# A change to a kernel

A Trainium2 kernel in Tile for eight cores. Each change is traced through the code before it is run; then its result is given, and at the end why.

## The inputs

From the reference program:

~~~python
kernel_name = 'mk_seq_postln_d2_jaxref_r8_37ae21'
~~~

The reference program's inputs, by name, type and shape, before any split over the cores:

~~~text
L0_attn_x: bfloat16 [4, 1024, 128]
L0_attn_t: bfloat16 [512, 128]
L0_ffn_w_shared_in: bfloat16 [128, 256]
L0_ffn_w_shared_out: bfloat16 [128, 128]
L0_ffn_w1_shared: bfloat16 [128, 256]
L0_ffn_w2: bfloat16 [8, 128, 128]
L0_ffn_w_gate: bfloat16 [128, 8]
L0_ffn_gate_bias: bfloat16 [8]
L1_attn_phazor: bfloat16 [128, 2]
L1_attn_phazor_init: bfloat16 [128, 2]
L1_attn_last_conv_re: bfloat16 [128]
L1_attn_last_conv_im: bfloat16 [128]
L1_ffn_w_shared_in: bfloat16 [128, 256]
L1_ffn_w_shared_out: bfloat16 [128, 128]
L1_ffn_w1_shared: bfloat16 [128, 256]
L1_ffn_w2: bfloat16 [8, 128, 128]
L1_ffn_w_gate: bfloat16 [128, 8]
L1_ffn_gate_bias: bfloat16 [8]
~~~

## The kernel

This version passes the check below.

~~~python
import concourse.bass as bass
from concourse import mybir
from concourse.replica_groups import get_dma_mask_from_physical, logical_to_physical_core_id, PhysicalAddress
bf16 = mybir.dt.bfloat16
f16 = mybir.dt.float16
f32 = mybir.dt.float32
Alu = mybir.AluOpType
Act = mybir.ActivationFunctionType
X_AX = mybir.AxisListType.X
SH = ("core_a", "core_b", "hbm")
EPS = 1e-5
def input_shard_spec():
    return {"L0_attn_x": (None, None, SH), "L0_attn_t": (None, SH)}
def kernel(tc, ins, outs):
    from contextlib import ExitStack
    with ExitStack() as st:
        _body(tc, ins, outs, st)
def _body(tc, ins, outs, st):
    nc = tc.nc
    out = outs[0]
    V, A, Gp, PE = nc.vector, nc.scalar, nc.gpsimd, nc.tensor
    cst = st.enter_context(tc.sbuf_pool(name="cst", bufs=1))
    wk = st.enter_context(tc.sbuf_pool(name="wk", bufs=2))
    dr = st.enter_context(tc.tile_pool(name="dr", bufs=1, space=bass.MemoryType.DRAM))
    ps = st.enter_context(tc.psum_pool(name="ps", bufs=1))
    def bank(name, tag, bufs, dt=f32):
        return ps.tile([128, 512], dt, name=name, tag=tag, bufs=bufs)
    def big(name):
        return bank(name, "big", 3)
    def acc_bank(name):
        return bank(name, "acc", 4)
    def tr_bank(name, dt=f32):
        return bank(name, "tr", 1, dt)
    def warm(dst, n):
        for _ in range(n):
            PE.matmul(dst, ident[:], wsrc, start=True, stop=True)
    st.enter_context(
        tc.manual_schedule(
            engines={mybir.EngineType.PE, mybir.EngineType.Activation, mybir.EngineType.DVE, mybir.EngineType.Pool}
        )
    )
    x_in, t_in = ins["L0_attn_x"], ins["L0_attn_t"]
    X = cst.tile([128, 4, 8, 16], bf16, name="X")
    TT = cst.tile([128, 640, 16], bf16, name="TT")
    tpad = dr.tile([256, 16], bf16, name="tpad")
    zt = cst.tile([128, 16], bf16, name="zt")
    praw = cst.tile([128, 6], bf16, name="praw")
    V.memset(zt[:], 0.0)
    def skew_ap(base, row0, nrows):
        a = base[row0 : row0 + 1, :]
        return bass.AP(a.tensor, a.offset, [[16, 64], [1, nrows * 16]])
    def flat(t):
        return t.rearrange("p u c -> p (u c)")
    W = []
    for L in ("L0_ffn", "L1_ffn"):
        d = {}
        d["win"] = cst.tile([128, 256], bf16, name=L + "win")
        d["w1"] = cst.tile([128, 256], bf16, name=L + "w1")
        d["wout"] = cst.tile([128, 128], bf16, name=L + "wout")
        d["w2"] = cst.tile([128, 8, 128], bf16, name=L + "w2")
        d["wg"] = cst.tile([128, 8], bf16, name=L + "wg")
        d["gb"] = cst.tile([1, 8], bf16, name=L + "gb")
        W.append(d)
    def load_small(q, L, d):
        q.dma_start(out=d["wg"][:], in_=ins[L + "_w_gate"][:, :])
        q.dma_start(out=d["w1"][:], in_=ins[L + "_w1_shared"][:, :])
        q.dma_start(out=d["win"][:], in_=ins[L + "_w_shared_in"][:, :])
        q.dma_start(out=d["gb"][:], in_=ins[L + "_gate_bias"][:].unsqueeze(0))
        q.dma_start(out=d["wout"][:], in_=ins[L + "_w_shared_out"][:, :])
    def load_w2(q, L, d):
        q.dma_start(out=d["w2"][:], in_=ins[L + "_w2"][:, :, :].rearrange("e h c -> h e c"))
    nc.sync.dma_start(out=X[:].rearrange("p b i c -> p (b i) c"), in_=x_in[:, :, :].rearrange("b (i j) c -> j (b i) c", j=128))
    nc.scalar.dma_start(out=tpad[192:256, :], in_=t_in[0:64, :])
    nc.sync.dma_start(out=flat(TT[0:64, 128:320, :]), in_=skew_ap(t_in, 1, 192))
    nc.scalar.dma_start(out=tpad[64:192, :], in_=zt[:])
    nc.sync.dma_start(out=flat(TT[0:64, 320:448, :]), in_=skew_ap(t_in, 193, 128))
    nc.scalar.dma_start(out=praw[:, 0:2], in_=ins["L1_attn_phazor"][:, :])
    nc.sync.dma_start(out=flat(TT[0:64, 448:576, :]), in_=skew_ap(t_in, 321, 128))
    nc.scalar.dma_start(out=tpad[0:64, :], in_=t_in[448:512, :])
    nc.sync.dma_start(out=flat(TT[0:64, 64:128, :]), in_=skew_ap(tpad, 129, 64))
    nc.sync.dma_start(out=flat(TT[0:64, 576:640, :]), in_=skew_ap(tpad, 1, 64))
    load_w2(nc.sync, "L0_ffn", W[0])
    load_small(nc.sync, "L0_ffn", W[0])
    nc.sync.dma_start(out=praw[:, 2:4], in_=ins["L1_attn_phazor_init"][:, :])
    nc.sync.dma_start(out=praw[:, 4:5], in_=ins["L1_attn_last_conv_re"][:].unsqueeze(1))
    nc.sync.dma_start(out=praw[:, 5:6], in_=ins["L1_attn_last_conv_im"][:].unsqueeze(1))
    flip = cst.tile([128, 128], bf16, name="flip")
    identb = cst.tile([128, 128], bf16, name="identb")
    ident = cst.tile([128, 128], f16, name="ident")
    wsrc = X[:].rearrange("p b i c -> p (b i c)")[:, 0:224]
    eps = cst.tile([128, 1], f32, name="eps")
    nhalf = cst.tile([128, 2], f32, name="nhalf")
    half = cst.tile([128, 1], f32, name="half")
    ones = cst.tile([1, 128], bf16, name="ones")
    iota = cst.tile([128, 512], f32, name="iota")
    scr = cst.tile([128, 1], f32, name="scr")
    for t, base, step in ((flip, -127, 1), (identb, 0, -1)):
        Gp.memset(t[:], 0.0)
        Gp.affine_select(
            out=t[:], in_=t[:], compare_op=Alu.not_equal, fill=1.0, base=base, pattern=[[step, 128]], channel_multiplier=1
        )
    Gp.memset(nhalf[:], -0.5)
    Gp.memset(half[:], 0.5)
    Gp.memset(eps[:], EPS)
    Gp.memset(ones[:], 1.0)
    A.activation(out=scr[:], in_=zt[:, 0:1], func=Act.Exp)
    a2s = cst.tile([128, 8, 64], f16, name="a2s")
    a2d = cst.tile([128, 8, 4, 16], f16, name="a2d")
    Kall = cst.tile([128, 8, 2], f32, name="Kall")
    Ks = cst.tile([128, 2], f32, name="Ks")
    x4 = cst.tile([128, 4, 128], bf16, name="x4")
    fin = cst.tile([128, 8, 4, 128], bf16, name="fin")
    cc = st.enter_context(tc.collective(replica_groups=[list(range(8))], shared_outs=[a2d[:], Kall[:], fin[:]], sems=6))
    s_a2a, s_k, *s_f = cc.sems
    Gp.tensor_copy(ident[:], identb[:])
    Gp.iota(iota[:], pattern=[[1, 512]], base=0, channel_multiplier=0, allow_small_or_imprecise_dtypes=True)
    sel = cst.tile([128, 8, 9], f32, name="sel")
    Gp.memset(sel[:], 0.0)
    for q in range(8):
        c = q - 1 if q % 2 else 8
        Gp.memset(sel[:, q, c : c + 1], 1.0)
    pf = cst.tile([128, 6], f32, name="pf")
    sm = cst.tile([128, 48], f32, name="sm")
    UB = cst.tile([128, 3, 17], f32, name="UB")
    UA = cst.tile([128, 3, 33], f32, name="UA")
    rt = cst.tile([128, 512], f32, name="rt")
    tmp = cst.tile([128, 2, 16], f32, name="tmp")
    msel = cst.tile([128, 9], f32, name="msel")
    def col(i, n=1):
        return sm[:, i : i + n]
    def stt(o, a, s, b, op0=Alu.mult, op1=Alu.add):
        return V.scalar_tensor_tensor(out=o, in0=a, scalar=s, in1=b, op0=op0, op1=op1)
    def ts(o, a, s, op=Alu.mult):
        return V.tensor_scalar(out=o, in0=a, scalar1=s, scalar2=None, op0=op)
    def table_head():
        V.tensor_copy(pf[:, 0:2], praw[:, 0:2])
        V.memset(UB[:, 0:3, 0:1], 0.0)
        V.tensor_mul(col(8, 2), pf[:, 0:2], pf[:, 0:2])
        V.memset(UA[:, 0:3, 0:1], 0.0)
        V.tensor_add(col(0), col(8), col(9))
        V.memset(UB[:, 1, 0:1], 1.0)
        V.memset(UA[:, 1, 0:1], 1.0)
        Gp.tensor_tensor(out=col(1), in0=col(0), in1=half[:], op=Alu.pow)
    def table_base1():
        ts(col(3), col(1), -1.0)
        V.reciprocal(col(2), col(1))
        A.activation(out=col(6), in_=col(1), func=Act.Exp, scale=-1.0)
        A.activation(out=rt[:], in_=iota[:], func=Act.Exp, scale=col(3))
        A.activation(out=scr[:], in_=zt[:, 0:1], func=Act.Silu)
    def table_base2():
        ts(UB[:, 1:3, 1], pf[:, 0:2], col(2))
    def power_step(P, k):
        ts(tmp[:, :, 0:k], P[:, 1:3, 1 : k + 1], P[:, 1, k : k + 1])
        h = (k + 1) // 2
        ts(P[:, 0, k - h + 1 : k + 1], P[:, 2, k - h + 1 : k + 1], -1.0)
        stt(P[:, 1:3, k + 1 : 2 * k + 1], P[:, 0:2, 1 : k + 1], P[:, 2, k : k + 1], tmp[:, :, 0:k])
    XF = cst.tile([128, 4, 8, 16], bf16, name="XF")
    pxf = tr_bank("pxf")
    PE.matmul(pxf[:], flip[:], X[:].rearrange("p b i c -> p b (i c)"), start=True, stop=True)
    pc = acc_bank("pc")
    PE.matmul(
        pc[:].rearrange("p (c f) -> p f c", c=16),
        identb[:],
        X[:].rearrange("p b i c -> p (b i) c"),
        start=True,
        stop=False,
        skip_group_check=True,
    )
    def conv_copy(d):
        hi = 128 * d + 128 if d < 4 else 576
        V.tensor_copy(flat(TT[64:128, 128 * d : hi, :]), flat(TT[0:64, 128 * d + 64 : hi + 64, :]))
    def conv_mm(d, last=False):
        for c in range(16):
            PE.matmul(
                pc[:].rearrange("p (c b i) -> p c b i", c=16, b=4)[:, c, :, d:8],
                TT[:, 128 * d : 128 + 128 * d, c],
                XF[:, :, 0 : 8 - d, c],
                start=False,
                stop=(last and c == 15),
                skip_group_check=True,
            )
    V.memset(TT[0:64, 0:64, :], 0.0)
    V.memset(TT[64:128, 576:640, :], 0.0)
    pid = nc.vector.partition_id()
    V.tensor_copy(msel[:], sel[:, bass.ds(pid, 1), :].rearrange("p a b -> p (a b)"))
    xfv = XF[:].rearrange("p b i c -> p (b i c)")
    V.tensor_copy(xfv, pxf[:])
    conv_copy(1)
    conv_mm(1)
    conv_copy(2)
    conv_mm(2)
    table_head()
    conv_copy(3)
    conv_mm(3)
    table_base1()
    table_base2()
    conv_copy(0)
    conv_mm(0)
    power_step(UB, 1)
    conv_copy(4)
    conv_mm(4, True)
    power_step(UB, 2)
    power_step(UB, 4)
    power_step(UB, 8)
    V.tensor_copy(UA[:, 1:3, 1], UB[:, 1:3, 16])
    ts(UB[:, 0, 9:17], UB[:, 2, 9:17], -1.0)
    pcv = pc[:].rearrange("p (c f) -> p f c", c=16)
    a2v = a2s[:].rearrange("p h (i c) -> p (h i) c", c=16)
    A.copy(a2v, pcv)
    inc = cc.remote_dma_broadcast_einops(
        a2d[:].rearrange("p q i c -> p q (i c)"), a2s[:], remote_sem=s_a2a, rearrange="R p S f -> S p R f"
    )
    cc.wait_inc(s_a2a, inc, acquire=[a2d[:]])
    for nm in ("w2", "wg", "w1", "win", "gb", "wout"):
        t = W[1][nm]
        Gp.memset(t[:, 0, 0:1] if nm == "w2" else t[:, 0:1], 0.0)
    load_w2(nc.sync, "L1_ffn", W[1])
    load_small(nc.sync, "L1_ffn", W[1])
    for k in (1, 2, 4):
        power_step(UA, k)
    CS = cst.tile([128, 2, 512], f16, name="CS")
    PQ = cst.tile([128, 2, 512], f16, name="PQ")
    E = cst.tile([128, 2, 512], f16, name="E")
    M = cst.tile([128, 2, 2, 256], f32, name="M")
    def table_half(h):
        def v(t):
            return t.rearrange("p k (a b) -> p k a b", b=16)
        tk = slice(256 * h, 256 * h + 256)
        ar, ai = (UA[:, k, 16 * h : 16 * h + 16].unsqueeze(2).to_broadcast([128, 16, 16]) for k in (1, 2))
        for k in range(2):
            br, bi = (UB[:, k + q, 0:16].unsqueeze(1).to_broadcast([128, 16, 16]) for q in (1, 0))
            Gp.tensor_mul(v(M[:, 0])[:, k], ar, br)
            Gp.tensor_mul(v(M[:, 1])[:, k], ai, bi)
            Gp.tensor_add(CS[:, k, tk], M[:, 0, k, :], M[:, 1, k, :])
    def table_e(k):
        Gp.tensor_mul(E[:, k, :], CS[:, k, :], rt[:])
    phr, phim = pf[:, 2:3], pf[:, 3:4]
    Dg = cst.tile([128, 3, 128], f16, name="Dg")
    def table_k():
        Gp.tensor_copy(KM[:, 0, 0:2], Ak)
        Gp.tensor_scalar(out=KM[:, 1, 0:1], in0=Ak[:, 1:2], scalar1=-1.0, scalar2=None, op0=Alu.mult)
        Gp.tensor_copy(KM[:, 1, 1:2], Ak[:, 0:1])
        Gp.tensor_copy(KT[:, 0, 2:3], Bk[:, 0:1])
        Gp.tensor_scalar(out=KT[:, 1, 2:3], in0=Bk[:, 1:2], scalar1=-1.0, scalar2=None, op0=Alu.mult)
        Gp.tensor_scalar(out=ll[:, 1:2], in0=ll[:, 1:2], scalar1=-1.0, scalar2=None, op0=Alu.mult)
        Gp.tensor_tensor(out=KP[:, :, 8], in0=ll, in1=msel[:, 8:9].to_broadcast([128, 2]), op=Alu.mult)
    def table_pq():
        for k, (x, y) in enumerate(((0, 2), (1, 0))):
            q = big("pq")
            PE.matmul(q[:], Dg[:, 0, :], CS[:, k, :], start=True, stop=False)
            PE.matmul(q[:], Dg[:, 1 if k else 2, :], CS[:, 1 - k, :], start=False, stop=True)
            A.copy(PQ[:, k, :], q[:])
    lam, ll, l512, t512, Ak, Bk = col(12, 3), col(16, 2), col(20, 3), col(24, 3), col(28, 2), col(30, 2)
    KM = cst.tile([128, 2, 3], f32, name="KM")
    KT = cst.tile([128, 2, 3], f32, name="KT")
    KP = cst.tile([128, 2, 9], f32, name="KP")
    K = cst.tile([128, 2], f32, name="K")
    def cmul(o, p, wr, wi, t):
        return [lambda: ts(col(t, 2), p[:, 1:3], wr), lambda: stt(o, p[:, 0:2], wi, col(t, 2))]
    def ua_steps():
        q = []
        for k in (8, 16):
            a, b, c = (slice(1, k + 1), slice(k // 2 + 1, k + 1), slice(k + 1, 2 * k + 1))
            q += [
                lambda k=k, a=a: ts(tmp[:, :, 0:k], UA[:, 1:3, a], UA[:, 1, k : k + 1]),
                lambda b=b: ts(UA[:, 0, b], UA[:, 2, b], -1.0),
                lambda k=k, a=a, c=c: stt(UA[:, 1:3, c], UA[:, 0:2, a], UA[:, 2, k : k + 1], tmp[:, :, 0:k]),
            ]
        return q + [lambda: ts(UA[:, 0, 17:33], UA[:, 2, 17:33], -1.0)]
    fill = [
        *ua_steps()[0:3],
        lambda: V.tensor_copy(pf[:, 2:6], praw[:, 2:6]),
        lambda: ts(lam, UB[:, 0:3, 1], col(6)),
        *ua_steps()[3:],
        *cmul(ll, lam, pf[:, 4:5], pf[:, 5:6], 34),
        lambda: ts(t512, UA[:, 0:3, 32], col(6)),
        lambda: ts(l512, t512, rt[:, 511:512]),
        *cmul(Ak, t512, phr, phim, 36),
        *cmul(Bk, l512, ll[:, 0:1], ll[:, 1:2], 38),
    ]
    def gap(n=1):
        for _ in range(n):
            if fill:
                fill.pop(0)()
    class Stats:
        def __init__(self, views, sq=False):
            self.views, self.n, self.sq = views, len(views), sq
            self.mv = wk.tile([128, 2, 2], f32, name="mv", tag="mv", bufs=6)
            self.rs = wk.tile([128, 2], f32, name="rs", tag="rs", bufs=6)
            self.ve = wk.tile([128, 2], f32, name="ve", tag="ve", bufs=6)
            self.bs = []
        def bn(self):
            for v in self.views:
                bs = wk.tile([128, 6], f32, name="bs", tag="bs", bufs=8)
                V.bn_stats(out=bs[:], in_=v)
                self.bs.append(bs)
        def ag(self):
            for i, bs in enumerate(self.bs):
                V.bn_aggr(out=self.mv[:, i, :], in_=bs[:])
        def fin(self):
            n = self.n
            if self.sq:
                A.activation(out=self.ve[:, 0:n], in_=self.mv[:, 0:n, 1], func=Act.Sqrt, bias=eps[:])
                return
            ts(self.ve[:, 0:n], self.mv[:, 0:n, 1], EPS, Alu.add)
            Gp.tensor_tensor(out=self.rs[:, 0:n], in0=self.ve[:, 0:n], in1=nhalf[:, 0:n], op=Alu.pow)
        def rec(self):
            if self.sq:
                V.reciprocal(self.rs[:, 0 : self.n], self.ve[:, 0 : self.n])
        def __getitem__(self, i):
            if i >= self.n:
                raise IndexError
            return self.views[i], self.mv[:, i, 0:1], self.rs[:, i : i + 1]
    def ln_stats(views):
        a, b = Stats(views[0:2]), Stats(views[2:4])
        a.bn()
        gap()
        a.ag()
        gap()
        a.fin()
        b.bn()
        gap()
        b.ag()
        gap()
        b.fin()
        return a, b
    def ln_norm(s, o, on_act=False):
        v, m, r = s
        if on_act:
            nb = wk.tile([128, 1], f32, name="nb", tag="nb", bufs=5)
            stt(nb[:], m, -1.0, r, op1=Alu.mult)
            A.activation(out=o, in_=v, func=Act.Identity, scale=r, bias=nb[:])
        else:
            V.tensor_scalar(out=o, in0=v, scalar1=m, scalar2=r, op0=Alu.subtract, op1=Alu.mult)
    def tr_tile():
        b = tr_bank("tr")
        return b[:, 0:256].bitcast(f16), b[:, 288:512]
    def tr_half(xn, h, pt):
        for i in (2 * h, 2 * h + 1):
            PE.transpose(pt[:, 128 * i : 128 * i + 128], xn[:, i, :], ident[:])
    def transpose_half(xn, xT, h, pt):
        tk = slice(256 * h, 256 * h + 256)
        tr_half(xn, h, pt)
        A.copy(xT[:, tk], pt[:, tk])
    def tiles(t):
        return [t[:, i, :] for i in range(4)]
    class Ffn:
        def __init__(self, xn, xT, w):
            self.xn, self.xT, self.w = xn, xT, w
            self.hs, self.p, self.g = [], [], []
            self.acc, self.zs, self.zw = [None] * 4, [None] * 4, [None] * 4
        def up_mm(self, p, h, c):
            tk = slice(256 * h, 256 * h + 256)
            for k, nm in enumerate(("w1", "win")):
                PE.matmul(p[:, 256 * k : 256 * k + 256], self.w[nm][:, c : c + 128], self.xT[:, tk], start=True, stop=True)
        def bias(self):
            pl = acc_bank("pl")[:, 0:16].rearrange("p (i e) -> p i e", e=8)
            PE.matmul(
                pl, ones[:], self.w["gb"][:].unsqueeze(1).to_broadcast([1, 2, 8]), start=True, stop=False, skip_group_check=True
            )
            return pl
        def up_a(self, h, pl):
            pa = big("pa")
            self.up_mm(pa, h, 0)
            for i in range(2):
                PE.matmul(
                    pl[:, i, :],
                    self.xT[:, 256 * h + 128 * i : 256 * h + 128 * i + 128],
                    self.w["wg"][:],
                    start=False,
                    stop=True,
                    skip_group_check=True,
                )
            sg = wk.tile([128, 512], f16, name="sg", tag="sg")
            A.activation(out=sg[:], in_=pa[:], func=Act.Silu)
            self.p.append([sg, pl])
        def up_b(self, h):
            pb = acc_bank("pb")
            self.up_mm(pb, h, 128)
            self.p[h].append(pb)
        def gate(self, h):
            hd = wk.tile([128, 2, 256], f16, name="hd", tag="hd")
            sg, _, pb = self.p[h]
            V.tensor_tensor(out=hd[:].rearrange("p k t -> p (k t)"), in0=pb[:], in1=sg[:], op=Alu.mult)
            self.hs.append(hd)
        def route(self, h):
            def g(name, n=8, dt=f32):
                return wk.tile([128, 2, n], dt, name=name, tag=name, bufs=3)
            m8, D, Th, dn, Ex, Mk, Wm = (g(n) for n in ("m8", "D", "Th", "dn", "Ex", "Mk", "Wm"))
            sx, rx, wd = g("sx", 1), g("rx", 1), g("wd", 8, f16)
            self.g.append(wd)
            pl, b2 = self.p[h][1], [128, 2, 8]
            first = [
                lambda: V.max(out=m8[:, 0, :], in_=pl[:, 0, :]),
                lambda: V.max(out=m8[:, 1, :], in_=pl[:, 1, :]),
                lambda: V.tensor_tensor(out=D[:], in0=pl, in1=m8[:, :, 0:1].to_broadcast(b2), op=Alu.subtract),
                lambda: V.tensor_tensor(out=Mk[:], in0=pl, in1=m8[:, :, 1:2].to_broadcast(b2), op=Alu.is_ge),
            ]
            def tanh():
                A.activation(out=Th[:], in_=D[:], func=Act.Tanh, scale=0.5)
            second = [
                lambda: V.tensor_scalar(out=dn[:], in0=Th[:], scalar1=-1.0, scalar2=1.0, op0=Alu.mult, op1=Alu.add),
                lambda: V.reciprocal(dn[:], dn[:]),
                lambda: stt(Ex[:], Th[:], 1.0, dn[:], op0=Alu.add, op1=Alu.mult),
                lambda: V.tensor_reduce(out=sx[:, :, 0], in_=Ex[:], axis=X_AX, op=Alu.add),
                lambda: V.tensor_tensor(out=Wm[:], in0=Ex[:], in1=Mk[:], op=Alu.mult),
                lambda: V.reciprocal(rx[:], sx[:]),
                lambda: V.tensor_tensor(out=wd[:], in0=Wm[:], in1=rx[:].to_broadcast(b2), op=Alu.mult),
            ]
            return first, tanh, second
        def down(self, i, direct=()):
            h, j = divmod(i, 2)
            self.zs[i] = []
            for k in range(2):
                zs = wk.tile([128, 128, 4], bf16, name="zs", tag="zs", bufs=8)
                z = big("z")
                PE.matmul(
                    z[:], self.hs[h][:, 0, 128 * j : 128 * j + 128], self.w["w2"][:, 4 * k : 4 * k + 4, :], start=True, stop=True
                )
                zv = z[:].rearrange("p (e c) -> p e c", e=4)
                if k in direct:
                    self.zs[i].append(zv.rearrange("p e c -> p c e"))
                else:
                    A.copy(zs[:].rearrange("p c e -> p e c"), zv)
                    self.zs[i].append(zs[:])
            self.zw[i] = [None, None]
        def weigh(self, i, k, eng=V):
            zw = wk.tile([128, 128, 4], bf16, name="zw", tag="zw", bufs=8)
            wd = self.g[i // 2][:, i % 2, 4 * k : 4 * k + 4]
            eng.tensor_tensor(
                out=zw[:], in0=self.zs[i][k], in1=wd.unsqueeze(1).to_broadcast([128, 128, 4]), op=Alu.mult
            )
            self.zw[i][k] = zw
        def summ(self, i):
            h, j = divmod(i, 2)
            a = acc_bank("acc")[:, 0:128]
            PE.matmul(a, self.hs[h][:, 1, 128 * j : 128 * j + 128], self.w["wout"][:], start=True, stop=False)
            PE.matmul(a, ident[:], self.xn[:, i, :], start=False, stop=False)
            for e in range(8):
                PE.matmul(a, ident[:], self.zw[i][e // 4][:, :, e % 4], start=False, stop=(e == 7))
            self.acc[i] = a
    def zip_emit(a, b):
        a, b = list(a), list(b)
        while a or b:
            for q in (a, b):
                if q:
                    q.pop(0)()
                else:
                    gap()
    def ffn_mid(f, xn, xT, sA, sB, tr):
        pt, wr = tr
        pl = f.bias()
        for i in range(2):
            ln_norm(sA[i], xn[:, i, :])
        transpose_half(xn, xT, 0, pt)
        f.up_a(0, pl)
        for i in range(2):
            ln_norm(sB[i], xn[:, 2 + i, :])
        gap(4)
        tr_half(xn, 1, pt)
        f.up_b(0)
        ra, ta, sa = f.route(0)
        ra[0]()
        ra[1]()
        V.tensor_copy(xT[:, 256:512], pt[:, 256:512])
        ra[2]()
        ra[3]()
        ta()
        gap()
        f.gate(0)
        f.up_a(1, f.bias())
        f.up_b(1)
        f.down(0)
        rb, tb, sb = f.route(1)
        zip_emit(sa, rb)
        tb()
        f.gate(1)
        for i in range(1, 4):
            f.down(i)
        return sb
    def ffn_back(f, sb, xo, wr, sq=False, mid=lambda: None):
        st_ = [None] * 4
        def weigh(i, k):
            f.weigh(i, k)
        if sq:
            A.activation(out=scr[:], in_=eps[:], func=Act.Sqrt)
        def acc(i):
            f.summ(i)
            st_[i] = Stats([f.acc[i]], sq)
        weigh(0, 0)
        sb[0]()
        weigh(0, 1)
        acc(0)
        sb[1]()
        weigh(1, 0)
        sb[2]()
        weigh(1, 1)
        acc(1)
        for u in sb[3:]:
            u()
            gap()
        st_[0].bn()
        weigh(2, 0)
        st_[0].ag()
        gap()
        st_[0].fin()
        weigh(2, 1)
        acc(2)
        st_[1].bn()
        weigh(3, 0)
        st_[1].ag()
        gap()
        st_[1].fin()
        weigh(3, 1)
        acc(3)
        st_[0].rec()
        ln_norm(st_[0][0], xo[0], True)
        st_[2].bn()
        gap()
        st_[2].ag()
        st_[1].rec()
        ln_norm(st_[1][0], xo[1], True)
        mid()
        st_[2].fin()
        st_[3].bn()
        gap()
        st_[3].ag()
        gap()
        st_[3].fin()
        st_[2].rec()
        ln_norm(st_[2][0], xo[2], False)
        return st_[3]
    x1 = cst.tile([128, 4, 128], f16, name="x1")
    x1T = cst.tile([128, 512], f16, name="x1T")
    x2 = cst.tile([128, 4, 128], f16, name="x2")
    x2T = cst.tile([128, 512], f16, name="x2T")
    def q3(t):
        return t.rearrange("p (q c) -> p q c", c=16)
    a2v = [a2d[:, :, i, :] for i in range(4)]
    tr = tr_tile()
    warm(tr[1], 28)
    f = Ffn(x1, x1T, W[0])
    sA, sB = ln_stats(a2v)
    table_half(0)
    sb = ffn_mid(f, x1, x1T, sA, sB, tr)
    table_half(1)
    tr2 = []
    def mid():
        tr2.extend(tr_tile())
        transpose_half(x2, x2T, 0, tr2[0])
        warm(tr2[1], 2)
    s3 = ffn_back(f, sb, tiles(x2), tr[1], False, mid)
    pt, wr = tr2
    AA = cst.tile([128, 2, 512], f16, name="AA")
    G = cst.tile([128, 2, 512], f16, name="G")
    Y = cst.tile([128, 2, 512], f16, name="Y")
    def rotate(h):
        tk = slice(256 * h, 256 * h + 256)
        V.tensor_tensor(out=AA[:, :, tk], in0=CS[:, :, tk], in1=x2T[:, tk].unsqueeze(1).to_broadcast([128, 2, 256]), op=Alu.mult)
    def scan(h, k):
        tk = slice(256 * h, 256 * h + 256)
        V.tensor_tensor_scan(
            out=G[:, k, tk],
            data0=col(6).to_broadcast([128, 256]),
            data1=AA[:, k, tk],
            initial=(G[:, k, 255:256] if h else 0.0),
            op0=Alu.mult,
            op1=Alu.add,
        )
    def back(h):
        tk = slice(256 * h, 256 * h + 256)
        V.tensor_mul(Y[:, :, tk], G[:, :, tk], PQ[:, :, tk])
    for k, c in enumerate((phr, phim)):
        A.activation(out=Dg[:, k, :], in_=ident[:], func=Act.Copy, scale=c)
    A.activation(out=Dg[:, 2, :], in_=Dg[:, 1, :], func=Act.Copy, scale=-1.0)
    ln_norm(s3[0], x2[:, 3, :])
    rotate(0)
    transpose_half(x2, x2T, 1, pt)
    table_pq()
    table_k()
    for k in range(2):
        table_e(k)
    acc3 = [acc_bank("l1acc")[:, 0:128] for i in range(4)]
    def tv(t, i):
        h, j = divmod(i, 2)
        return t[:, 256 * h + j : 256 * h + 256 : 2]
    def acc_y(h):
        for i in (2 * h, 2 * h + 1):
            for k in range(2):
                PE.matmul(acc3[i], tv(Y[:, k, :], i), ident[:], start=False, stop=False)
    for i, a in enumerate(acc3):
        PE.matmul(a, tv(x2T, i), ident[:], start=True, stop=False)
    warm(wr, 10)
    scan(0, 0)
    scan(0, 1)
    rotate(1)
    scan(1, 0)
    scan(1, 1)
    V.tensor_tensor(
        out=KT[:, :, 0:2], in0=KM[:, :, 0:2], in1=G[:, :, 511].unsqueeze(1).to_broadcast([128, 2, 2]), op=Alu.mult
    )
    back(0)
    V.tensor_reduce(out=Ks[:], in_=KT[:], axis=X_AX, op=Alu.add)
    inc = cc.remote_dma_broadcast_einops(Kall[:], Ks[:], remote_sem=s_k, repeat="R p f -> S p R f")
    cc.wait_inc(s_k, inc, acquire=[Kall[:]])
    back(1)
    acc_y(0)
    acc_y(1)
    warm(wr, 4)
    V.tensor_tensor(
        out=KP[:, :, 0:8],
        in0=Kall[:].rearrange("p r f -> p f r"),
        in1=msel[:, 0:8].unsqueeze(1).to_broadcast([128, 2, 8]),
        op=Alu.mult,
    )
    V.tensor_reduce(out=K[:], in_=KP[:], axis=X_AX, op=Alu.add)
    dK = cst.tile([128, 2, 128], f16, name="dK")
    for k in range(2):
        ts(dK[:, k, :], ident[:], K[:, k : k + 1])
    x3 = cst.tile([128, 4, 128], f16, name="x3")
    x3T = cst.tile([128, 512], f16, name="x3T")
    tr = tr_tile()
    for i, a in enumerate(acc3):
        for k in range(2):
            PE.matmul(a, tv(E[:, k, :], i), dK[:, k, :], start=False, stop=(k == 1))
    warm(tr[1], 14)
    f = Ffn(x3, x3T, W[1])
    sA, sB = ln_stats(acc3)
    sb = ffn_mid(f, x3, x3T, sA, sB, tr)
    ov = out[:, :, :].rearrange("b s c -> (b s c)").rearrange("(r h p f) -> p r h f", r=8, h=2, p=128)
    s3 = ffn_back(f, sb, tiles(x4), tr[1], True)
    s3.rec()
    ln_norm(s3[0], x4[:, 3, :])
    def phys(k):
        return PhysicalAddress.from_phys(logical_to_physical_core_id(k))
    for arm in tc.SwitchCoreId([mybir.EngineType.Pool, mybir.EngineType.SP], n=128):
        rank = arm.logical % 8
        chip = [phys(arm.logical - rank + q) for q in range(8)]
        masks = [get_dma_mask_from_physical(q.phys, chip[0].phys) for q in chip]
        for i in range(4):
            cc.remote_dma(
                fin[:, rank, i, :],
                x4[:, i, :],
                remote_sem=s_f[i],
                pid=chip[0].pnc,
                routing_id=chip[0].rid,
                dma_engine_mask=masks[rank],
            )
            if rank == 0:
                cc.wait_inc(s_f[i], sum(bin(m).count("1") for m in masks), acquire=[fin[:, :, i, :]])
                if i % 2:
                    nc.sync.dma_start(
                        out=ov[:, :, i // 2, :], in_=fin[:, :, i - 1 : i + 1, :].rearrange("p r i c -> p r (i c)")
                    )
~~~

## The check

Each version is built for the chip and then run in the instruction-level simulator with its race detector on. The run must end, and the outputs must be finite and agree with the reference within bounds. A version can fail by a data race, a semaphore race, a deadlock, NaN or inf, wrong values, a read of memory that it has not written, or a refusal by the build. The simulator fills memory that was never written with NaN and refuses most reads of bytes that still belong to an earlier tile. Tile gives a tile its slot at its first write; tiles of one tag take their slots in the order in which the code first writes them, while other ready work may be reordered; a deadlock over slots is found when the kernel is built.

## Change 1, to the kernel above

~~~diff
--- before.py
+++ after.py
@@ -89,7 +89,6 @@
     ident = cst.tile([128, 128], f16, name="ident")
     wsrc = X[:].rearrange("p b i c -> p (b i c)")[:, 0:224]
     eps = cst.tile([128, 1], f32, name="eps")
-    nhalf = cst.tile([128, 2], f32, name="nhalf")
     half = cst.tile([128, 1], f32, name="half")
     ones = cst.tile([1, 128], bf16, name="ones")
     iota = cst.tile([128, 512], f32, name="iota")
@@ -99,7 +98,6 @@
         Gp.affine_select(
             out=t[:], in_=t[:], compare_op=Alu.not_equal, fill=1.0, base=base, pattern=[[step, 128]], channel_multiplier=1
         )
-    Gp.memset(nhalf[:], -0.5)
     Gp.memset(half[:], 0.5)
     Gp.memset(eps[:], EPS)
     Gp.memset(ones[:], 1.0)
@@ -146,7 +144,6 @@
         V.reciprocal(col(2), col(1))
         A.activation(out=col(6), in_=col(1), func=Act.Exp, scale=-1.0)
         A.activation(out=rt[:], in_=iota[:], func=Act.Exp, scale=col(3))
-        A.activation(out=scr[:], in_=zt[:, 0:1], func=Act.Silu)
     def table_base2():
         ts(UB[:, 1:3, 1], pf[:, 0:2], col(2))
     def power_step(P, k):
@@ -207,6 +204,7 @@
     pcv = pc[:].rearrange("p (c f) -> p f c", c=16)
     a2v = a2s[:].rearrange("p h (i c) -> p (h i) c", c=16)
     A.copy(a2v, pcv)
+    A.activation(out=scr[:], in_=eps[:], func=Act.Sqrt)
     inc = cc.remote_dma_broadcast_einops(
         a2d[:].rearrange("p q i c -> p q (i c)"), a2s[:], remote_sem=s_a2a, rearrange="R p S f -> S p R f"
     )
@@ -222,12 +220,12 @@
     PQ = cst.tile([128, 2, 512], f16, name="PQ")
     E = cst.tile([128, 2, 512], f16, name="E")
     M = cst.tile([128, 2, 2, 256], f32, name="M")
-    def table_half(h):
+    def table_half(h, ks=(0, 1)):
         def v(t):
             return t.rearrange("p k (a b) -> p k a b", b=16)
         tk = slice(256 * h, 256 * h + 256)
         ar, ai = (UA[:, k, 16 * h : 16 * h + 16].unsqueeze(2).to_broadcast([128, 16, 16]) for k in (1, 2))
-        for k in range(2):
+        for k in ks:
             br, bi = (UB[:, k + q, 0:16].unsqueeze(1).to_broadcast([128, 16, 16]) for q in (1, 0))
             Gp.tensor_mul(v(M[:, 0])[:, k], ar, br)
             Gp.tensor_mul(v(M[:, 1])[:, k], ai, bi)
@@ -283,11 +281,11 @@
             if fill:
                 fill.pop(0)()
     class Stats:
-        def __init__(self, views, sq=False):
-            self.views, self.n, self.sq = views, len(views), sq
+        def __init__(self, views):
+            self.views, self.n = views, len(views)
             self.mv = wk.tile([128, 2, 2], f32, name="mv", tag="mv", bufs=6)
             self.rs = wk.tile([128, 2], f32, name="rs", tag="rs", bufs=6)
-            self.ve = wk.tile([128, 2], f32, name="ve", tag="ve", bufs=6)
+            self.sd = wk.tile([128, 2], f32, name="sd", tag="sd", bufs=6)
             self.bs = []
         def bn(self):
             for v in self.views:
@@ -299,31 +297,30 @@
                 V.bn_aggr(out=self.mv[:, i, :], in_=bs[:])
         def fin(self):
             n = self.n
-            if self.sq:
-                A.activation(out=self.ve[:, 0:n], in_=self.mv[:, 0:n, 1], func=Act.Sqrt, bias=eps[:])
-                return
-            ts(self.ve[:, 0:n], self.mv[:, 0:n, 1], EPS, Alu.add)
-            Gp.tensor_tensor(out=self.rs[:, 0:n], in0=self.ve[:, 0:n], in1=nhalf[:, 0:n], op=Alu.pow)
+            A.activation(out=self.sd[:, 0:n], in_=self.mv[:, 0:n, 1], func=Act.Sqrt, bias=eps[:])
         def rec(self):
-            if self.sq:
-                V.reciprocal(self.rs[:, 0 : self.n], self.ve[:, 0 : self.n])
+            V.reciprocal(self.rs[:, 0 : self.n], self.sd[:, 0 : self.n])
         def __getitem__(self, i):
             if i >= self.n:
                 raise IndexError
             return self.views[i], self.mv[:, i, 0:1], self.rs[:, i : i + 1]
-    def ln_stats(views):
+    def ln_stats(views, xn):
         a, b = Stats(views[0:2]), Stats(views[2:4])
         a.bn()
         gap()
         a.ag()
-        gap()
         a.fin()
         b.bn()
-        gap()
+        a.rec()
         b.ag()
-        gap()
         b.fin()
-        return a, b
+        for i in range(2):
+            ln_norm(a[i], xn[:, i, :])
+        b.rec()
+        gap()
+        A.activation(out=scr[:], in_=eps[:], func=Act.Silu)
+        for i in range(2):
+            ln_norm(b[i], xn[:, 2 + i, :])
     def ln_norm(s, o, on_act=False):
         v, m, r = s
         if on_act:
@@ -341,9 +338,10 @@
     def transpose_half(xn, xT, h, pt):
         tk = slice(256 * h, 256 * h + 256)
         tr_half(xn, h, pt)
-        A.copy(xT[:, tk], pt[:, tk])
+        V.tensor_copy(xT[:, tk], pt[:, tk])
     def tiles(t):
         return [t[:, i, :] for i in range(4)]
+    SIDE = ((0, 1), (1, 1), (2, 1))
     class Ffn:
         def __init__(self, xn, xT, w):
             self.xn, self.xT, self.w = xn, xT, w
@@ -378,10 +376,12 @@
             pb = acc_bank("pb")
             self.up_mm(pb, h, 128)
             self.p[h].append(pb)
-        def gate(self, h):
+        def gate(self, h, parts=1):
             hd = wk.tile([128, 2, 256], f16, name="hd", tag="hd")
             sg, _, pb = self.p[h]
-            V.tensor_tensor(out=hd[:].rearrange("p k t -> p (k t)"), in0=pb[:], in1=sg[:], op=Alu.mult)
+            hv, n = hd[:].rearrange("p k t -> p (k t)"), 512 // parts
+            for c in range(0, 512, n):
+                V.tensor_tensor(out=hv[:, c : c + n], in0=pb[:, c : c + n], in1=sg[:, c : c + n], op=Alu.mult)
             self.hs.append(hd)
         def route(self, h):
             def g(name, n=8, dt=f32):
@@ -447,16 +447,14 @@
                     q.pop(0)()
                 else:
                     gap()
-    def ffn_mid(f, xn, xT, sA, sB, tr):
+    def ffn_mid(f, xn, xT, views, tr, side=lambda: None):
         pt, wr = tr
         pl = f.bias()
-        for i in range(2):
-            ln_norm(sA[i], xn[:, i, :])
+        ln_stats(views, xn)
         transpose_half(xn, xT, 0, pt)
         f.up_a(0, pl)
-        for i in range(2):
-            ln_norm(sB[i], xn[:, 2 + i, :])
-        gap(4)
+        side()
+        gap(3)
         tr_half(xn, 1, pt)
         f.up_b(0)
         ra, ta, sa = f.route(0)
@@ -467,7 +465,7 @@
         ra[3]()
         ta()
         gap()
-        f.gate(0)
+        f.gate(0, 2)
         f.up_a(1, f.bias())
         f.up_b(1)
         f.down(0)
@@ -478,15 +476,14 @@
         for i in range(1, 4):
             f.down(i)
         return sb
-    def ffn_back(f, sb, xo, wr, sq=False, mid=lambda: None):
+    def ffn_back(f, sb, xo, wr, side, mid=lambda: None):
         st_ = [None] * 4
         def weigh(i, k):
-            f.weigh(i, k)
-        if sq:
-            A.activation(out=scr[:], in_=eps[:], func=Act.Sqrt)
+            f.weigh(i, k, Gp if (i, k) in side else V)
+        A.activation(out=scr[:], in_=eps[:], func=Act.Sqrt)
         def acc(i):
             f.summ(i)
-            st_[i] = Stats([f.acc[i]], sq)
+            st_[i] = Stats([f.acc[i]])
         weigh(0, 0)
         sb[0]()
         weigh(0, 1)
@@ -540,17 +537,16 @@
     tr = tr_tile()
     warm(tr[1], 28)
     f = Ffn(x1, x1T, W[0])
-    sA, sB = ln_stats(a2v)
-    table_half(0)
-    sb = ffn_mid(f, x1, x1T, sA, sB, tr)
-    table_half(1)
+    sb = ffn_mid(f, x1, x1T, a2v, tr, lambda: [table_half(0), table_half(1, (0,))])
     tr2 = []
     def mid():
         tr2.extend(tr_tile())
         transpose_half(x2, x2T, 0, tr2[0])
         warm(tr2[1], 2)
-    s3 = ffn_back(f, sb, tiles(x2), tr[1], False, mid)
+    s3 = ffn_back(f, sb, tiles(x2), tr[1], SIDE, mid)
+    s3.rec()
     pt, wr = tr2
+    table_half(1, (1,))
     AA = cst.tile([128, 2, 512], f16, name="AA")
     G = cst.tile([128, 2, 512], f16, name="G")
     Y = cst.tile([128, 2, 512], f16, name="Y")
@@ -625,10 +621,9 @@
             PE.matmul(a, tv(E[:, k, :], i), dK[:, k, :], start=False, stop=(k == 1))
     warm(tr[1], 14)
     f = Ffn(x3, x3T, W[1])
-    sA, sB = ln_stats(acc3)
-    sb = ffn_mid(f, x3, x3T, sA, sB, tr)
+    sb = ffn_mid(f, x3, x3T, acc3, tr)
     ov = out[:, :, :].rearrange("b s c -> (b s c)").rearrange("(r h p f) -> p r h f", r=8, h=2, p=128)
-    s3 = ffn_back(f, sb, tiles(x4), tr[1], True)
+    s3 = ffn_back(f, sb, tiles(x4), tr[1], SIDE)
     s3.rec()
     ln_norm(s3[0], x4[:, 3, :])
     def phys(k):
~~~

### Trace

1. Hunks in order.
- `nhalf` and its memset are removed. The Silu warm-up in `table_base1` is removed, and a Sqrt warm-up on `scr`/`eps` is added after `A.copy(a2v, pcv)`.
- `table_half` takes `ks`.
- `Stats`: tag `ve` becomes `sd` (6 buffers). `fin` is always ScalarE Sqrt and `rec` always a VectorE reciprocal.
- `ln_stats` takes `xn`, contains the four normalisations and a Silu warm-up, and loses two net `gap()` calls.
- `transpose_half` copies with V. `SIDE` is added. `gate` gains `parts`.
- `ffn_mid` calls `ln_stats` after `f.bias()`, then `side()` after `f.up_a(0, pl)`, with `gap(4)` becoming `gap(3)`.
- `ffn_back` takes `side` and sends three `weigh` calls to Gp.
- Layer 0 passes the lambda `[table_half(0), table_half(1, (0,))]`. `table_half(1)` after `ffn_mid` goes, and `table_half(1, (1,))` comes after `ffn_back`. `s3.rec()` is added.

2. Does any use of a removed name remain? `nhalf` was read only in the old `fin`, which is gone. `ve`, `sq`, `sA` and `sB` have no reader left. `half` stays for `table_head`. `eps` is written by `Gp.memset(eps[:], EPS)` long before the new Sqrt. `scr` is a scratch output. Nothing dangles.

3. Statistics slots. Layer 0 makes two `Stats` in `ln_stats` and four in `ffn_back`, six each of `mv`, `rs` and `sd`, so layer 1 begins reusing slots. Each `rs` of layer 0 is last read by a `ln_norm` placed before layer 1. `sd` is written by A in `fin` and read by V in `rec`. In `ln_stats`, `a.fin()` precedes `a.rec()` and `b.fin()` precedes `b.rec()`. In `ffn_back`, items 0, 1 and 2 each get `rec()` after `fin()`, and item 3 gets `s3.rec()` in both layers before `ln_norm(s3[0], ...)`. Every reciprocal has its input.

4. Could `pl` deadlock in layer 1? `acc3` holds all four `acc` banks, and `f.bias()` asks for a fifth tile before `ln_stats(acc3)` reads the banks. The bias matmul on PE therefore needs `acc3[0]` released, whose last reader is `ln_norm(a[0], xn[:, 0, :])` on V. On the way, V needs `a.fin()` from A and the `acc3` matmuls, which PE issues before the bias matmul. Neither A nor V needs a later PE instruction there. The old text also issued `f.bias()` ahead of the releasing normalisations, but the closing fact is the one-way wait from PE to V.

5. Are the new engine operands legal? `weigh` on Gp reads `self.zs[i][k]`. `f.down` is called with `direct=()`, so these are SBUF tiles filled by `A.copy`. `wd` is SBUF and `zw` is SBUF. The Trainium skill's PSUM page bars GpSimd from PSUM only, so these operands are clear of it. For `(0, 1)` and `(1, 1)` the weights come from `sa`, emitted in `ffn_mid`. For `(2, 1)` they come from `sb`, all of which is emitted before that call. `V.tensor_copy(xT[:, tk], pt[:, tk])` reads PSUM as f16 and writes SBUF, which is legal. `gate(0, 2)` covers columns 0:256 and 256:512 of `hd`, the whole tile.

6. Table production moved, so who writes `UA` before `side()`? `table_half(0)` reads `UA[:, k, 16 * h : 16 * h + 16]` for k = 1, 2, that is columns 0 to 15. `table_half(1, (0,))` reads columns 16 to 31.
Writers in program order:
- `table_head` writes column 0.
- `V.tensor_copy(UA[:, 1:3, 1], UB[:, 1:3, 16])` writes column 1.
- `power_step(UA, 1)` writes column 2, k = 2 writes columns 3 and 4, and k = 4 writes columns 5 to 8.
Columns 9 and up come only from `ua_steps()`, which sits in `fill` and is popped by `gap()`.

7. How does `fill` begin? Items 0, 1 and 2 are the k = 8 triple:
- item 0 writes `tmp`;
- item 1 writes `UA[:, 0, 5:9]`;
- item 2 is the `stt` that writes `UA[:, 1:3, 9:17]`.
Item 3 copies `praw` into `pf` and item 4 forms `lam`. Items 5 to 7 are the k = 16 triple, and item 7 writes `UA[:, 1:3, 17:33]`.

8. How many pops come before `side()`? The old `ln_stats` had four gaps, so items 0 to 3 were out before `table_half(0)`, and columns 9 to 16 existed. The new `ln_stats` has one `gap()` after `a.bn()` and one after `b.rec()`. `f.bias`, `transpose_half`, `f.up_a` and `warm` pop nothing, and `gap` is not called earlier. So exactly two pops occur, items 0 and 1. `side()` then runs, and only afterwards does `gap(3)` pop item 2.

9. Is there an ordering that could still put item 2 first? Tracing is plain Python: the Gp multiplications are recorded before the `stt` that writes columns 9 to 16. Dependencies follow that order, so the `stt` becomes a write after read and waits for the multiplications. No earlier write to columns 9 to 31 exists in rows 1 and 2; the only memsets of `UA` touch column 0. The tile is in `cst` with one buffer and its own name, so these bytes are not another tile's leftovers. They hold the fill value, NaN.

10. What follows: `Gp.tensor_mul(v(M[:, 0])[:, k], ar, br)` for h = 0 covers a = 0..15, b = 0..15. From a = 9, meaning token 144 onward, the product is NaN, and `CS[:, k, 144:256]` becomes NaN for both k. With h = 1 and k = 0, a reads columns 16 to 31, so all of `CS[:, 0, 256:512]` is NaN. `table_half(1, (1,))` comes late enough to be valid but does not rewrite these parts. `rotate`, `table_pq` and `table_e` read `CS`, so NaN would enter the scans, `K` and the outputs on every core.

11. Remaining places. The `ks` split writes distinct `M[:, :, k]` parts. The Sqrt and Silu warm-ups affect table choice only. The final collectives are untouched.

12. Weighing: slots, engines and PSUM order close. The moved table calls precede their producer on every schedule, because only two pops come before `side()`. The bytes lie inside an allocated, partly written tile that the simulator has filled with NaN, so the expected first sign is NaN in the `M` products and `CS`. A report naming the unwritten read itself is the second possibility.

Verdict before the run: it produces NaN or inf (chance of passing: 3 in 100).

### Result

The version read memory that it had not written, or went out of bounds.

~~~text
concourse.bass_interp.WorkerFailure: Worker process crashed during simulation: 1 (exit code 1), 4 (exit code 1), 6 (exit code 1), 8 (exit code 1)
Worker 1 raised RuntimeError: Attempt to read data for sbuf tensor UA_188 (id: 40) accessed memory that's partially uninitialized
(The other workers' errors are in this exception's `raised`, and on stderr.)
~~~

## Trying a fix

Steps 6 to 8 found it: the unwritten bytes of UA_188 (id 40) are columns 9 to 31, which side() reads after two pops. A repair must pop fill items 2 to 7 first; gap(6) before side() does so without undoing the moved table work.

~~~diff
--- before.py
+++ after.py
@@ -454,6 +454,6 @@
         transpose_half(xn, xT, 0, pt)
         f.up_a(0, pl)
+        gap(6)
         side()
-        gap(3)
         tr_half(xn, 1, pt)
         f.up_b(0)
~~~

Two pops in `ln_stats` and six before `side()` make eight, so item 7 has written columns 17 to 32 of rows 1 and 2, and item 2 columns 9 to 16. The `UB` columns read are complete by then. All 17 fill items still leave before `table_k`, and in layer 1 the list is empty. The added vector work waits on no later PE instruction. What remains is a fault hidden in the new engine order or in the Sqrt route. Chance of passing: 88 in 100.

The patched version passed the check.

The pass confirms the pop count; the patched version was not run on a chip. The patch cures the fault: eight pops put items 2 and 7 ahead of `side()`, whose two table calls stay where the change put them. The try's "must pop fill items 2 to 7 first" is too strong: items 3 and 4 write nothing that `side()` reads. Another place to mend is the order of `fill`: with the k = 16 triple before items 3 and 4, six pops would do.

## Why change 1 failed

The rule comes from the message: a read such as this one by `Gp.tensor_mul`, which reaches unwritten bytes of an SBUF tensor, is refused. Deferred work is recorded only when `gap()` pops it, and a reader recorded earlier gets no order behind it.

The kernel before the change kept the rule: it popped four items before `table_half(0)`, and ran `table_half(1)` after `ffn_mid`.

A chip would be harmed (not run): the code multiplies bytes that it has not yet written, so `CS[:, :, 144:256]` and `CS[:, 0, 256:512]` depend on whatever those bytes held; `CS[:, 1, 256:512]` is made later by `table_half(1, (1,))` from written columns.

The trace in hindsight. The cause was found, but the predicted sign was wrong. Steps 6 to 8 decided it, and their counts hold on recount.

Step 12 is false: "the expected first sign is NaN in the `M` products and `CS`". The simulator refused the read of `UA` itself, before any product; the trace ranked that report only second, so its verdict of NaN or inf is wrong too. Its words that the moved table calls precede their producer hold for `table_half(0)` and `table_half(1, (0,))` only; `table_half(1, (1,))` comes after it, as step 10 says. Accordingly, step 10's spread of NaN to the outputs was never reached.

The result bears out step 9: no order put item 2 ahead of the read. The build, which is where a deadlock over slots is found, went through, so step 4's conclusion stands. The first run stopped before the final collectives and the Gp `weigh` calls; the patched version ran through both and passed.

To carry over. When a change moves a reader earlier or removes `gap()` calls that pop deferred work from a list, count the pops before the reader and compare them with the index of the item that writes its columns; a read such as `Gp.tensor_mul` makes here, which reaches unwritten columns of a partly written tile, is reported at the read, before any NaN result.
